# A change to a kernel

A Trainium2 kernel in raw Bass. Each change is traced through the code before it is run; then its result is given, and at the end why.

## The inputs

From the reference program:

~~~python
kernel_name = 'mk_gps_d1_gnn_r8_e12f5e'
~~~

The reference program's inputs, by name, type and shape:

~~~text
x: float32 [1250, 512]
src: int32 [41250]
dst: int32 [41250]
L0_gnn_W_self: float32 [512, 512]
L0_gnn_W_neigh: float32 [512, 512]
L0_gnn_b: float32 [512]
L0_mix_W_qkv: float32 [1536, 512]
L0_mix_b_qkv: float32 [1536]
L0_mix_W_out: float32 [512, 512]
L0_mix_b_out: float32 [512]
L0_ffn_router_w1: float32 [128, 512]
L0_ffn_router_b1: float32 [128]
L0_ffn_router_w2: float32 [8, 128]
L0_ffn_router_b2: float32 [8]
L0_ffn_norm_s_w: float32 [512]
L0_ffn_norm_s_b: float32 [512]
L0_ffn_norm_t_w: float32 [512]
L0_ffn_norm_t_b: float32 [512]
L0_ffn_sp_in_w: float32 [4, 1536, 512]
L0_ffn_sp_in_b: float32 [4, 1536]
L0_ffn_sp_out_w: float32 [4, 512, 512]
L0_ffn_sp_out_b: float32 [4, 512]
L0_ffn_tq_w: float32 [4, 512, 512]
L0_ffn_tq_b: float32 [4, 512]
L0_ffn_tk_w: float32 [4, 512, 512]
L0_ffn_tk_b: float32 [4, 512]
L0_ffn_tv_w: float32 [4, 512, 512]
L0_ffn_tv_b: float32 [4, 512]
L0_ffn_tp_w: float32 [4, 512, 512]
L0_ffn_tp_b: float32 [4, 512]
L0_ffn_cross_in_w: float32 [1536, 512]
L0_ffn_cross_in_b: float32 [1536]
L0_ffn_cross_out_w: float32 [512, 512]
L0_ffn_cross_out_b: float32 [512]
L0_ffn_norm_mlp_w: float32 [512]
L0_ffn_norm_mlp_b: float32 [512]
L0_ffn_mlp_w1: float32 [2048, 512]
L0_ffn_mlp_b1: float32 [2048]
L0_ffn_mlp_w2: float32 [512, 2048]
L0_ffn_mlp_b2: float32 [512]
~~~

## The kernel

This version passes the check below. Parts that the changes do not touch are left out, as marked.

~~~python
import numpy as np
from contextlib import ExitStack
import concourse.bass as bass
from concourse import mybir
F32 = mybir.dt.float32
F32R = mybir.dt.float32r
F16 = mybir.dt.float16
BF16 = mybir.dt.bfloat16
I32 = mybir.dt.int32
ACT = mybir.ActivationFunctionType
ALU = mybir.AluOpType
AX = mybir.AxisListType
NODES, D, HEADS, EXPERTS = 1250, 512, 8, 4
HD = D // HEADS
SCALE = HD ** -0.5
TOK = 125
NT = NODES // TOK
FB = D // 128
NP = 418
TP = 3 * NP
# ... lines 21 to 23 left out
NCH = EDGES // (ET * CH)
EPC = ET * CH
WIN = 32
NW = 40
# ... lines 28 to 31 left out
EPS = 1e-5
MLPQ = 4
BLK = FB * 128
V_GNN, V_MIX, V_MIXO = 0, 4, 16
V_SW, V_SB, V_TW, V_TB = 20, 24, 28, 32
V_CIN, V_COUT, V_MW, V_MB, V_M1, V_M2, V_R1 = 36, 48, 52, 56, 60, 76, 80
NVEC = 81
def slots_of(lengths):
    out = []
# ... lines 41 to 47 stand in the diff
        if SLOTS[k - d] == SLOTS[k]:
            return d
    return None
def since_in_loop(base, length, passes, r):
# ... lines 52 to 58 stand in the diff
AGG_OF, AGG_BANK = [0, 2, 3, 4], [0, 0, 3, 0]
RING = 4
OUT_BANK = 4
T_BANK, T_BANKS = 5, 3
AHEAD = 3
def score_plan(causal):
    plan, at = [], 1
    for n in range(2 * NT):
# ... lines 67 to 80 left out
        at = (at + count) % RING
# ... lines 82 to 84 left out
    for bank, first, n in pieces:
# ... lines 86 to 90 left out
def build(nc, A, out):
    ctx = ExitStack()
    with ctx:
        def sem(name):
            return ctx.enter_context(nc.semaphore(name))
        place = {"end": -(-nc.sbuf_base // 64) * 64}
        def sb(name, shape, dt, pos=None):
            pos = place["end"] if pos is None else pos
            size = 2 if dt in (F16, BF16) else 4
            for s in shape[1:]:
                size *= s
            place["end"] = pos + -(-size // 64) * 64
            assert place["end"] <= nc.sbuf_usable_end, name
            return nc.alloc_sbuf_tensor_at(name, shape, dt, offset=pos)
        ident = sb("ident", [128, 128], F32)
        identb = sb("identb", [128, 128], BF16)
        causal_mask = sb("causal_mask", [TOK, 3 * TOK], BF16)
        vecs = sb("vecs", [128, NVEC], F32)
# ... lines 109 to 112 left out
        w_raw = sb("w_raw", [128, 3, BLK], F32)
        w_hi = sb("w_hi", [128, 3, BLK], F32R)
        w_lo = sb("w_lo", [128, 3, BLK], F32R)
        xa_at = place["end"]
        xa_hi = sb("xa_hi", [128, FB, TP], F32R)
        xa_lo = sb("xa_lo", [128, FB, TP], F32R)
        xb_at = place["end"]
        xb_hi = sb("xb_hi", [128, FB, TP], F32R)
        xb_lo = sb("xb_lo", [128, FB, TP], F32R)
        feat_at = place["end"]
        feat = sb("feat", [128, FB, TP], F32)
        work_at = place["end"]
        tok_a = sb("tok_a", [TOK, NT, D], F32, work_at)
# ... lines 126 to 163 left out
        tok_b = sb("tok_b", [TOK, NT, D], F32, tok_b_at)
# ... lines 165 to 171 left out
        mean_col = sb("mean_col", [TOK, 1], F32)
        pooled = sb("pooled", [128, FB], F32)
        route = sb("route", [1, 64], F32)
# ... lines 175 to 181 stand in the diff
        q_stack = sb("q_stack", [128, 2, TP], F32R, work_at)
        k_hi = sb("k_hi", [128, 2, TP], F32R)
        k_lo = sb("k_lo", [128, 2, TP], F32R)
        v_feat = sb("v_feat", [128, TP], F32)
        v_tok = sb("v_tok", [TOK, NT, 2, 128], F32R)
        probs = sb("probs", [TOK, PROBS, NODES], F32)
        pt_hi = sb("pt_hi", [TOK, PT, 4 * TOK], F32R)
# ... lines 189 to 194 stand in the diff
        d_xt = nc.dram_tensor("d_xt", [2, 128, FB, TP], F32, kind="Internal").ap()
        s_const = sem("s_const")
        s_constv = sem("s_constv")
# ... lines 198 to 201 left out
        s_w_raw = [sem(f"s_w_raw{i}") for i in range(3)]
        s_w_split = sem("s_w_split")
        s_w_hi = sem("s_w_hi")
        s_w_used = sem("s_w_used")
        s_tr = sem("s_tr")
# ... lines 207 to 211 left out
        s_tmp = sem("s_tmp")
# ... lines 213 to 236 left out
        s_mixout = sem("s_mixout")
        s_x1 = sem("s_x1")
        s_st = sem("s_st")
# ... lines 240 to 246 stand in the diff
        s_route = sem("s_route")
        s_route_act = sem("s_route_act")
        s_ld_ev = sem("s_ld_ev")
# ... lines 250 to 268 left out
        s_o_half = sem("s_o_half")
        s_o = sem("s_o")
        s_xc_hi = sem("s_xc_hi")
# ... lines 272 to 295 stand in the diff
        NBATCH = [2 * sum(g + 1 if c else 5 for g in range(5)) for _, _, c in ATT]
        DELAY = [1, 0, 1]
        DELAY_DVE = [0, 0, 0]
# ... lines 299 to 351 left out
        def _(sp):
# ... lines 353 to 357 left out
            def weights(k, slot, ago, source):
                if ago is not None:
                    sp.wait_ge(s_w_split, k - ago + 1)
                sp.dma_start(w_raw[:, slot, :], source).then_inc(s_w_raw[slot], 16)
            def block_of(name, index):
                return A[name][bass.ds(index, 1), :, :].rearrange("o p n -> (o p) n")
# ... lines 364 to 386 left out
            for a, (name, base, _) in enumerate(ATT):
# ... lines 388 to 399 left out
                if a == 0:
                    sp.wait_ge(s_tr_act, 24)
                    sp.wait_ge(s_tmp, 24)
                    sp.dma_start(d_xt[0], f32(xb_hi[:, :, :])).then_inc(s_xt_st, 16)
                    sp.dma_start(d_xt[1], f32(xb_lo[:, :, :])).then_inc(s_xt_st, 16)
# ... lines 405 to 408 left out
                for j in range(4):
                    k = base + 12 + j
                    weights(k, SLOTS[k], since(k), block_of("w_" + name, first + 12 + j))
                if a == 0:
                    sp.wait_ge(s_w_used, base + 12)
# ... lines 414 to 432 stand in the diff
            pool.memset(ident[:, :], 0.0).then_inc(s_const, 1)
            pool.wait_ge(s_const, 1)
            pool.affine_select(out=ident[:, :], in_=ident[:, :], compare_op=ALU.not_equal, fill=1.0, base=0,
# ... lines 436 to 444 left out
            def carry_wait(column=20):
                return pool.tensor_tensor(pool_tick[:, column:column + 1], pool_tick[:, 21:22], pool_tick[:, 22:23], ALU.add)
            pool.memset(pool_tick[:, :], 0.0).then_inc(s_const, 1)
            pool.wait_ge(s_const, 9)
            def split(k, slot, ago, count):
                pool.wait_ge(s_w_raw[slot], 16 * count)
                if ago is not None:
                    pool.wait_ge(s_w_used, k - ago + 1)
                carry_wait()
# ... lines 454 to 459 stand in the diff
            def split_at(k):
                split(k, SLOTS[k], since(k), nth(k))
            def split_loop(base, length, i, r):
                per_pass = sum(x % 3 == r % 3 for x in range(length))
                split(base + length * i + r, r % 3, since_in_loop(base, length, 4, r), nth(base + r) + per_pass * i)
# ... lines 465 to 471 left out
            pool.wait_ge(s_x1, NT)
            pool.memset(mean_col[:, :], 1.0 / NODES).then_inc(s_const, 1)
            pool.iota(expert_no_i[:, :], [[0, 2], [1, EXPERTS]], base=-100, channel_multiplier=0).then_inc(s_const, 1)
            for a, (_, base, causal) in enumerate(ATT):
# ... lines 476 to 478 left out
                def prob(n, i):
                    pool.wait_ge(s_recip, 20 * (4 * a + i) + n + 1)
                    carry_wait(n)
                    p = probs[:, n % PROBS, 0:plan[n][0]]
                    pool.tensor_scalar(p, p, stats[:, n % PROBS, 7:8], 1.0, ALU.mult, ALU.mult).then_inc(s_prob, 1)
                with pool.Fori(0, 3) as i:
                    for n in range(10):
                        prob(n, i)
                    for r in range(3):
                        split_loop(base, 3, i + 1, r)
                    for n in range(10, 20):
                        prob(n, i)
# ... lines 491 to 503 stand in the diff
            flat = lambda ap: ap.rearrange("p (a n) -> p a n", a=3)
            act.wait_ge(s_constv, 2)
            def ln_root(n):
                act.wait_ge(s_ln, 8 * n + 3)
                act.activation(ln_r[:, 1, :], ln_r[:, 0, :], ACT.Sqrt).then_inc(s_ln_sqrt, 1)
            def banks_to_feature(base, targets):
                m = base
                for t0, nt in TB:
                    for f in range(FB):
                        act.wait_ge(s_tr, m + 1)
                        for x, (dst, sc, bi) in enumerate(targets):
                            o = dst[:, f, t0 * TOK:(t0 + nt) * TOK]
                            src = ps[:, 6 + m % 2, 0:nt * TOK]
                            if sc is None:
                                ins = act.activation(o, src, ACT.Copy)
                            else:
                                ins = act.activation(o, src, ACT.Identity, scale=vecs[:, sc + f:sc + f + 1],
                                                     bias=vecs[:, bi + f:bi + f + 1])
                        ins.then_inc(s_tr_act, 1)
                        m += 1
            ln_root(0)
            banks_to_feature(0, [(xa_hi, None, None)])
            act.activation(small[:, 6:7], small[:, 5:6], ACT.Copy).then_inc(s_win_free, 2)
# ... lines 527 to 542 left out
            with act.Fori(0, 4) as i:
                def mix_in(dst, bank, r, s):
                    act.wait_ge(s_w_used, W_MIX + 3 * i + (r + 1))
                    act.activation(flat(dst[:, :]), wide(bank), ACT.Identity,
                                   bias=vecs[:, bass.ds(V_MIX + 4 * r + i, 1)]).then_inc(s, 1)
# ... lines 548 to 568 left out
            for a, (name, base, causal) in enumerate(ATT):
# ... lines 570 to 574 left out
                with act.Fori(0, 4) as i:
                    P = 4 * a + i
                    act.wait_ge(s_w_used, base + 3 * i + 1)
                    for h in range(2):
                        lo = 64 * h
                        act.activation(flat(k_hi[lo:lo + 64, h, :]), ps[lo:lo + 64, 0:3, 0:NP], ACT.Identity,
                                       bias=bias[lo:lo + 64, bass.ds(b0 + i, 1)]).then_inc(s_k_hi, 1)
                    act.wait_ge(s_w_used, base + 3 * i + 2)
                    for h in range(2):
                        lo = 64 * h
                        act.activation(flat(q_stack[lo:lo + 64, h, :]), ps[lo:lo + 64, 3:6, 0:NP], ACT.Identity,
                                       bias=bias[lo:lo + 64, bass.ds(b0 + 4 + i, 1)]).then_inc(s_q_hi, 1)
# ... lines 587 to 594 left out
                    def half_out(g):
# ... lines 596 to 600 left out
                        act.activation(o_half[64 * h:64 * h + 64, :], ps[64 * (1 - h):64 * (1 - h) + 64, OUT_BANK, 0:2 * TOK],
                                       ACT.Copy).then_inc(s_o_half, 1)
                    act.wait_ge(s_w_used, base + 3 * i + 3)
                    v_bias = bias[:, bass.ds(b0 + 8 + i, 1)]
                    act.activation(v_feat[:, 2 * NP:TP], ps[:, 0, 0:NP], ACT.Identity, bias=v_bias)
                    act.activation(v_feat[:, 0:2 * NP].rearrange("p (a n) -> p a n", a=2), ps[:, 6:8, 0:NP],
                                   ACT.Identity, bias=v_bias).then_inc(s_v, 1)
# ... lines 608 to 618 left out
                    for what, m, g, b in order_behind(a, DELAY[a]):
                        if what == "s":
                            exps(m)
                        if what == "t":
                            act.wait_ge(s_pt, BASE_B[a] + nb * i + (m + 1))
                            if m >= PT:
                                act.wait_ge(s_pv, BASE_B[a] + nb * i + (m - PT + 1))
                            act.activation(pt_hi[:, m % PT, :], ps[0:TOK, T_BANK + m % T_BANKS, 0:4 * TOK], ACT.Copy)\
# ... lines 627 to 634 stand in the diff
                        act.wait_ge(s_xt_st, 32)
                        act.wait_ge(s_w_used, base + 12 + j + 1)
                        act.activation(flat(xb_hi[:, j, :]), wide(3 * (j % 2)), ACT.Identity,
                                       bias=sp_vecs[:, 12 + j:13 + j]).then_inc(s_pj_a, 1)
# ... lines 639 to 663 stand in the diff
            flat = lambda ap: ap.rearrange("p (a n) -> p a n", a=3)
            dve.memset(f32(xa_hi[:, :, NODES:TP]), 0.0)
            dve.memset(f32(xa_lo[:, :, NODES:TP]), 0.0)
            dve.memset(small[:, :], 0.0).then_inc(s_constv, 1)
            dve.wait_ge(s_const, 2)
            dve.tensor_copy(identb[:, :], ident[:, :]).then_inc(s_constv, 1)
            def norm(n, src, dst):
                for t in range(NT):
                    ins = dve.bn_stats(ln_stats[:, t, :], src[:, t, :])
                ins.then_inc(s_ln, 1)
                dve.wait_ge(s_ln, 8 * n + 1)
                for t in range(NT):
                    ins = dve.bn_aggr(ln_mv[:, t, :], ln_stats[:, t, :])
                ins.then_inc(s_ln, 1)
                dve.wait_ge(s_ln, 8 * n + 2)
                v, r, q, h = (ln_r[:, x, :] for x in range(4))
                dve.tensor_scalar(v, ln_mv[:, :, 1], EPS, None, ALU.add).then_inc(s_ln, 1)
                dve.wait_ge(s_ln_sqrt, n + 1)
                dve.reciprocal(q, r).then_inc(s_ln, 1)
                dve.wait_ge(s_ln, 8 * n + 4)
                dve.tensor_tensor(h, q, q, ALU.mult).then_inc(s_ln, 1)
                dve.wait_ge(s_ln, 8 * n + 5)
                dve.tensor_tensor(h, h, v, ALU.mult).then_inc(s_ln, 1)
                dve.wait_ge(s_ln, 8 * n + 6)
                dve.tensor_scalar(h, h, -0.5, 1.5, ALU.mult, ALU.add).then_inc(s_ln, 1)
                dve.wait_ge(s_ln, 8 * n + 7)
                dve.tensor_tensor(r, q, h, ALU.mult).then_inc(s_ln, 1)
                dve.wait_ge(s_ln, 8 * n + 8)
                for t in range(NT):
                    dve.tensor_scalar(dst[:, t, :], src[:, t, :], ln_mv[:, t, 0:1], ln_r[:, 1, t:t + 1],
                                      ALU.subtract, ALU.mult).then_inc(s_ln_done, 1)
            def banks_to_feature(base, targets):
                m = base
                for t0, nt in TB:
                    for f in range(FB):
                        dve.wait_ge(s_tr_act, m - GAP[base] + 1)
                        span = slice(t0 * TOK, (t0 + nt) * TOK)
                        src = ps[:, 6 + m % 2, 0:nt * TOK]
                        if targets[0][2] is None:
# ... lines 703 to 709 stand in the diff
                                ins = dve.tensor_scalar(norm_tmp[:, x, 0:nt * TOK], src, vecs[:, sc + f:sc + f + 1],
                                                        vecs[:, bi + f:bi + f + 1], ALU.mult, ALU.add)
                            ins.then_inc(s_tr_dve, 1)
                            dve.wait_ge(s_tr_dve, m - GAP[base] + 1)
                            for x, (hi, lo, sc, bi) in enumerate(targets):
                                ins = dve.tensor_tensor(lo[:, f, span], norm_tmp[:, x, 0:nt * TOK], f32(hi[:, f, span]),
                                                        ALU.subtract)
                                ins.then_inc(s_tmp, 1)
                        m += 1
# ... lines 719 to 865 left out
            for a, (name, base, causal) in enumerate(ATT):
# ... lines 867 to 871 left out
                with dve.Fori(0, 4) as i:
# ... lines 873 to 924 left out
                    for what, m, g, b in order_behind(a, DELAY_DVE[a]):
# ... lines 926 to 928 left out
                        if what == "t":
# ... lines 930 to 936 left out
                            dve.tensor_tensor(pt_lo[:, m % PT, :], ps[0:TOK, T_BANK + m % T_BANKS, 0:4 * TOK],
                                              f32(pt_hi[:, m % PT, :]), ALU.subtract).then_inc(s_pt_lo, 1)
                        if what == "o":
# ... lines 940 to 945 stand in the diff
                        .then_inc(s_xc_lo, 1)
                for j in range(FB):
                    bank = wide(3 * (j % 2))
                    if name == "sp":
                        dve.wait_ge(s_pj_a, j + 1)
                        dve.scalar_tensor_tensor(flat(xb_lo[:, j, :]), bank, sp_vecs[:, 12 + j:13 + j],
                                                 flat(f32(xb_hi[:, j, :])), ALU.add, ALU.subtract).then_inc(s_pj_d, 1)
                    if name == "tp":
                        dve.wait_ge(s_w_used, base + 12 + j + 1)
                        if j:
                            dve.wait_ge(s_pj_d, 4 + 3 * j)
                        dve.scalar_tensor_tensor(flat(proj_tmp[:, :]), bank, tp_vecs[:, 12 + j:13 + j],
                                                 flat(f32(xa_hi[:, j, :])), ALU.add, ALU.add).then_inc(s_pj_d, 1)
                        dve.wait_ge(s_pj_d, 4 + 3 * j + 1)
                        dve.tensor_tensor(proj_tmp[:, :], proj_tmp[:, :], f32(xa_lo[:, j, :]), ALU.add).then_inc(s_pj_d, 1)
# ... lines 961 to 992 stand in the diff
                pe.wait_ge(s_w_split, k + 1)
                parts = ((w_hi, x_hi), (w_hi, x_lo), (w_lo, x_hi))
                for c in range(FB):
                    for n, (w, x) in enumerate(parts):
                        for p in range(3):
                            ins = pe.matmul(ps[:, (bank + p) % 8, 0:NP], w[:, slot, 128 * c:128 * c + 128],
                                            x[:, c, NP * p:NP * p + NP], start=(first and c == 0 and n == 0),
                                            stop=(last and c == FB - 1 and n == 2))
                ins.then_inc(s_w_used, 1)
            def to_feature(base, norm_no, src):
                m = base
                for t0, nt in TB:
                    pe.wait_ge(s_ln_done, NT * norm_no + t0 + nt)
                    for f in range(FB):
                        if m - base >= 2:
                            pe.wait_ge(s_tr_dve, TRD[base] + (m - base) - 1)
                        for t in range(nt):
                            ins = pe.transpose(ps[:, 6 + m % 2, t * TOK:(t + 1) * TOK],
                                               src[:, t0 + t, 128 * f:128 * f + 128], ident[0:TOK, 0:TOK])
                        ins.then_inc(s_tr, 1)
                        m += 1
            def to_nodes(base, readers, read_base):
                for t in range(NT):
                    if t >= 2:
                        pe.wait_ge(readers, read_base + t - 1)
                    for f in range(FB):
                        ins = pe.transpose(ps[0:TOK, 6 + t % 2, 128 * f:128 * f + 128],
                                           feat[:, f, t * TOK:(t + 1) * TOK], ident[:, :])
                    ins.then_inc(s_tr, 1)
# ... lines 1022 to 1136 left out
            for a, (name, base, causal) in enumerate(ATT):
# ... lines 1138 to 1147 left out
                with pe.Fori(0, 4) as i:
# ... lines 1149 to 1188 left out
                    for what, m, g, b in order(a):
# ... lines 1190 to 1202 left out
                        if what == "p":
                            pe.wait_ge(s_pt_lo, BASE_B[a] + nb * i + (m + 1))
                            if b == 0 and g >= 1:
                                pe.wait_ge(s_o, 10 * P + g)
                            for x in range(2):
                                kt = 2 * b + x
                                for part in (pt_hi, pt_lo):
                                    ins = pe.matmul(ps[:, OUT_BANK, 0:2 * TOK], v_tok[:, kt, g // 5, :],
                                                    part[:, m % PT, 2 * TOK * x:2 * TOK * (x + 1)],
                                                    start=(kt == 0 and part is pt_hi),
# ... lines 1213 to 1247 stand in the diff
    g = {k: np.asarray(v) for k, v in inputs.items()}
    def blocks(w):
        o, n = w.shape[-2:]
        w = w.reshape(-1, o // 128, 128, n // 512, 4, 128)
        return w.transpose(0, 1, 3, 5, 4, 2)
    def flat(b):
        return np.ascontiguousarray(b).reshape(-1, 128, BLK)
    def columns(v):
        return np.swapaxes(v.reshape(v.shape[:-1] + (-1, 128)), -1, -2)
    def kqv(w):
        q, k, v = np.split(w, 3, axis=-2)
        return np.concatenate([k, q, v], axis=-2)
    def kqv_b(v):
# ... lines 1261 to 1268 stand in the diff
        "x": np.ascontiguousarray(g["x"]),
        "src": np.ascontiguousarray(g["src"]),
        "dst": np.ascontiguousarray(g["dst"]),
        "w_gnn": flat(np.stack([blocks(g["L0_gnn_W_self"])[0, :, 0], blocks(g["L0_gnn_W_neigh"])[0, :, 0]], axis=1)),
# ... lines 1273 to 1280 stand in the diff
            g[p + "norm_mlp_w"], g[p + "norm_mlp_b"], g[p + "mlp_b1"], g[p + "mlp_b2"], g[p + "router_b1"])], axis=1)),
        "v_sp": np.ascontiguousarray(np.concatenate([columns(kqv_b(g[p + "sp_in_b"])), columns(g[p + "sp_out_b"])], axis=2)),
        "v_tp": np.ascontiguousarray(np.concatenate([columns(g[p + n]) for n in ("tk_b", "tq_b", "tv_b", "tp_b")], axis=2)),
# ... lines 1284 to 1294 left out
~~~

## The check

Each version is built for the chip and then run in the instruction-level simulator with its race detector on. The run must end, and the outputs must be finite and agree with the reference within bounds. A version can fail by a data race, a semaphore race, a deadlock, NaN or inf, wrong values, a read of memory that it has not written, or a refusal by the build. The simulator fills memory that was never written with NaN and refuses most reads of bytes that still belong to an earlier tile. The race detector takes semaphore waits and drains, with what follows from them, as order. Queue order serves between TensorE's matmuls and transposes, except in the row-tile case below; on another engine it does not order a compute instruction's write after an earlier compute instruction's read, whatever the distance. It also counts as data races, when nothing orders them, two engines on one PSUM bank and 32-partition quadrant, reads included; two matmuls from different row tiles of one tiling mode into one bank and quadrant; and two Pool instructions in which different Q7 cores both read or both write the same 16 partitions, the cores being counted from each operand's start partition. A wait on an engine's compute instruction covers its earlier compute instructions. Most reads of SBUF or PSUM bytes last written under another tensor's name are refused, padding included.

## Change 1, to the kernel above

~~~diff
--- before.py
+++ after.py
@@ -41,7 +41,7 @@
     for n in lengths:
         out += [r % 3 for r in range(n)]
     return out
-STRETCH = [8] + [3] * 4 + [4] + ([3] * 4 + [4]) * 3 + [8] * 4
+STRETCH = [8] + [3] * 4 + [4] + ([3] * 4 + [4]) * 3
 SLOTS = slots_of(STRETCH)
 def since(k):
     for d in range(1, k + 1):
@@ -52,7 +52,11 @@
     return min(since(base + length * i + r) for i in range(passes))
 W_GNN, W_MIX, W_MIXO = 0, 8, 20
 W_SP, W_TP, W_CR, W_MLP = 24, 40, 56, 72
-assert len(SLOTS) == W_MLP + 32
+assert len(SLOTS) == W_MLP
+MLP_ORDER = [("up", 0), ("up", 1), ("down", 0), ("up", 2), ("down", 1), ("up", 3), ("down", 2), ("down", 3)]
+MLP_BLOCKS = [(kind, i, r) for kind, i in MLP_ORDER for r in range(4)]
+def block_no(kind, i, r):
+    return MLP_BLOCKS.index((kind, i, r))
 PROBS, PT = 5, 4
 ROUTE_STEPS = 10
 EDGE_KEYS, EDGE_INSIDE, EDGE_BOUNDS, EDGE_DONE = 9, 21, 25, 28
@@ -175,7 +179,6 @@
         expert_no = sb("expert_no", [1, 2 * EXPERTS], F32)
         expert_no_i = sb("expert_no_i", [1, 2 * EXPERTS], I32)
         route_i = sb("route_i", [1, 2], I32)
-        mlp_tmp = sb("mlp_tmp", [128, 2, TP], F32)
         xc_hi = sb("xc_hi", [128, FB, TP], F32R, work_at)
         xc_lo = sb("xc_lo", [128, FB, TP], F32R)
         proj_tmp = sb("proj_tmp", [128, TP], F32)
@@ -189,6 +192,32 @@
         pt_lo = sb("pt_lo", [TOK, PT, 4 * TOK], F32R)
         o_half = sb("o_half", [128, 2 * TOK], F32)
         stats = sb("stats", [TOK, PROBS, 8], F32)
+        oc_hi = sb("oc_hi", [128, FB, TP], F32R, xa_at)
+        oc_lo = sb("oc_lo", [128, FB, TP], F32R)
+        wout_hi = sb("wout_hi", [128, FB, D], F32R, xb_at)
+        wout_lo = sb("wout_lo", [128, FB, D], F32R)
+        tok_z = sb("tok_z", [TOK, NT, D], F32)
+        bias_out = sb("bias_out", [TOK, D], F32)
+        assert place["end"] <= feat_at
+        tok_x = sb("tok_x", [TOK, NT, D], F32, feat_at)
+        post_at = place["end"]
+        h2_hi = sb("h2_hi", [128, FB, TP], F32R, post_at)
+        h2_lo = sb("h2_lo", [128, FB, TP], F32R)
+        down_hi = sb("down_hi", [128, FB, D], F32R)
+        down_lo = sb("down_lo", [128, FB, D], F32R)
+        bend = sb("bend", [128, 4, 4 * TOK], F32)
+        x1_back = sb("x1_back", [TOK, 4, D], F32)
+        bias_down = sb("bias_down", [TOK, D], F32)
+        mlp_tmp = sb("mlp_tmp", [128, 2, TP], F32)
+        end_stats = sb("end_stats", [TOK, NT, 6], F32)
+        end_mv = sb("end_mv", [TOK, NT, 2], F32)
+        end_r = sb("end_r", [TOK, 4, NT], F32)
+        last_hi = sb("last_hi", [128, FB, D], F32R, post_at)
+        last_lo = sb("last_lo", [128, FB, D], F32R)
+        assert place["end"] <= post_at + 4 * FB * TP
+        hid_hi = [sb(f"hid_hi{x}", [128, FB, TP], F32R, at) for x, at in ((0, xa_at), (1, xb_at))]
+        hid_lo = [sb(f"hid_lo{x}", [128, FB, TP], F32R, at + 4 * FB * TP) for x, at in ((0, xa_at), (1, xb_at))]
+        down_w = lambda i: (down_hi, down_lo) if i < 3 else (last_hi, last_lo)
         ps = ctx.enter_context(nc.psum_tensor("ps", [128, 8, 512], F32))
         d_x1 = nc.dram_tensor("d_x1", [TOK, NT, D], F32, kind="Internal").ap()
         d_xn = nc.dram_tensor("d_xn", [TOK, NT, D], F32, kind="Internal").ap()
@@ -240,7 +269,6 @@
         s_st_xn = sem("s_st_xn")
         s_x_again = sem("s_x_again")
         s_xn_back = sem("s_xn_back")
-        s_x1_back = sem("s_x1_back")
         s_xt_st = sem("s_xt_st")
         s_xt_ld = sem("s_xt_ld")
         s_pool_mm = sem("s_pool_mm")
@@ -272,24 +300,38 @@
         s_xc_lo = sem("s_xc_lo")
         s_pj_a = sem("s_pj_a")
         s_pj_d = sem("s_pj_d")
-        s_zero = sem("s_zero")
-        s_b2 = sem("s_b2")
+        s_oc_hi = sem("s_oc_hi")
+        s_oc_lo = sem("s_oc_lo")
+        s_ld_bias = sem("s_ld_bias")
+        s_ld_down = sem("s_ld_down")
+        s_resid = sem("s_resid")
+        s_proj = sem("s_proj")
+        s_sum = sem("s_sum")
+        s_end = sem("s_end")
+        s_end_sqrt = sem("s_end_sqrt")
+        s_z = sem("s_z")
+        s_z_tr = sem("s_z_tr")
+        s_bend = sem("s_bend")
+        s_h2_hi = sem("s_h2_hi")
+        s_h2 = sem("s_h2")
+        s_x1_back = [sem(f"s_x1_back{x}") for x in range(2)]
+        s_base = sem("s_base")
+        s_m_raw = [sem(f"s_m_raw{x}") for x in range(3)]
+        s_m_hi = sem("s_m_hi")
+        s_m_split = sem("s_m_split")
+        s_up = sem("s_up")
+        s_down = sem("s_down")
         s_gelu = sem("s_gelu")
         s_hid_hi = sem("s_hid_hi")
         s_hid = sem("s_hid")
         s_acc = sem("s_acc")
-        s_sum2 = sem("s_sum2")
-        s_final = sem("s_final")
         s_out = sem("s_out")
         f32 = lambda ap: ap.bitcast(F32)
         TR1 = 12
         TR2 = TR1 + NT
         TR3 = TR2 + 12
-        TR4 = TR3 + NT
-        TR5 = TR4 + 12
-        TR6 = TR5 + NT
-        GAP = {0: 0, TR2: NT, TR4: 2 * NT}
-        TRD = {0: 0, TR2: 12, TR4: 24}
+        GAP = {0: 0, TR2: NT}
+        TRD = {0: 0, TR2: 12}
         TB = [(0, 4), (4, 4), (8, 2)]
         ATT = [
             ("sp", W_SP, False), ("tp", W_TP, True), ("cr", W_CR, False)]
@@ -414,19 +456,36 @@
                     sp.wait_ge(s_xt_st, 32)
                     sp.dma_start(f32(xa_hi[:, :, :]), d_xt[0]).then_inc(s_xt_ld, 16)
                     sp.dma_start(f32(xa_lo[:, :, :]), d_xt[1]).then_inc(s_xt_ld, 16)
-            sp.wait_ge(s_w_used, W_MLP)
+            sp.wait_ge(s_w_used, W_CR + 12)
             sp.wait_ge(s_st_xn, 16)
-            sp.dma_start(tok_b[:, :, :], d_xn).then_inc(s_xn_back, 16)
-            with sp.Fori(0, MLPQ) as i:
-                for r in range(8):
-                    weights(W_MLP + 8 * i + r, r % 3, since_in_loop(W_MLP, 8, 4, r), block_of("w_mlp", 8 * i + r))
-            sp.wait_ge(s_tr, TR5)
+            sp.dma_start(tok_z[:, :, :], d_xn).then_inc(s_xn_back, 16)
+            sp.dma_start(bias_out[:, :], A["bias_out"]).then_inc(s_ld_bias, 16)
+            def mlp_weights(n):
+                if n < 3:
+                    sp.wait_ge(s_w_split, W_CR + 16)
+                else:
+                    sp.wait_ge(s_m_split, n - 2)
+                sp.dma_start(w_raw[:, n % 3, :], block_of("w_mlp", n)).then_inc(s_m_raw[n % 3], 16)
+            for n in range(3):
+                mlp_weights(n)
+            sp.wait_ge(s_oc_lo, 3)
             sp.wait_ge(s_st, 16)
-            sp.dma_start(tok_b[:, :, :], d_x1).then_inc(s_x1_back, 16)
+            sp.dma_start(bias_down[:, :], A["bias_down"]).then_inc(s_ld_down, 16)
+            for x in range(2):
+                sp.dma_start(x1_back[:, 2 * x:2 * x + 2, :], d_x1[:, 2 * x:2 * x + 2, :]).then_inc(s_x1_back[x], 16)
+            for n in range(3, 8):
+                mlp_weights(n)
+                if n < 6:
+                    x = n - 1
+                    sp.wait_ge(s_base, 4 * (x - 1))
+                    sp.dma_start(x1_back[:, x % 2 * 2:x % 2 * 2 + 2, :], d_x1[:, 2 * x:2 * x + 2, :])\
+                        .then_inc(s_x1_back[x % 2], 16)
+            for n in range(8, len(MLP_BLOCKS)):
+                mlp_weights(n)
             out_dram = out.rearrange("(t p) d -> p t d", p=TOK)
             for t in range(0, NT, 2):
-                sp.wait_ge(s_final, t + 2)
-                sp.dma_start(out_dram[:, t:t + 2, :], tok_b[:, t:t + 2, :]).then_inc(s_out, 16)
+                sp.wait_ge(s_acc, 3 * NT + t + 2)
+                sp.dma_start(out_dram[:, t:t + 2, :], tok_x[:, t:t + 2, :]).then_inc(s_out, 16)
             sp.wait_ge(s_out, 16 * NT // 2)
         @block.gpsimd
         def _(pool):
@@ -454,6 +513,15 @@
                 pool.tensor_copy(w_hi[:, slot, :], w_raw[:, slot, :]).then_inc(s_w_hi, 1)
                 pool.wait_ge(s_w_hi, k + 1)
                 pool.tensor_tensor(w_lo[:, slot, :], w_raw[:, slot, :], f32(w_hi[:, slot, :]), ALU.subtract)\
+                    .then_inc(s_w_split, 1)
+            def split_out(j):
+                k = W_CR + 12 + j
+                pool.wait_ge(s_w_raw[SLOTS[k]], 16 * nth(k))
+                pool.wait_ge(s_w_used, W_CR + 12)
+                carry_wait()
+                pool.tensor_copy(wout_hi[:, j, :], w_raw[:, SLOTS[k], :]).then_inc(s_w_hi, 1)
+                pool.wait_ge(s_w_hi, k + 1)
+                pool.tensor_tensor(wout_lo[:, j, :], w_raw[:, SLOTS[k], :], f32(wout_hi[:, j, :]), ALU.subtract)\
                     .then_inc(s_w_split, 1)
             def nth(k):
                 return SLOTS[:k + 1].count(SLOTS[k])
@@ -491,13 +559,50 @@
                 for n in range(10):
                     prob(n, 3)
                 for j in range(3):
-                    split_at(base + 12 + j)
+                    split_out(j) if a == 2 else split_at(base + 12 + j)
                 for n in range(10, 20):
                     prob(n, 3)
-                split_at(base + 15)
-            with pool.Fori(0, MLPQ) as i:
-                for r in range(8):
-                    split_loop(W_MLP, 8, i, r)
+                split_out(3) if a == 2 else split_at(base + 15)
+            pool.wait_ge(s_xn_back, 16)
+            pool.wait_ge(s_ld_bias, 16)
+            for t in range(NT):
+                pool.tensor_tensor(tok_z[:, t, :], tok_z[:, t, :], bias_out[:, :], ALU.add).then_inc(s_resid, 1)
+            def split_mlp(n):
+                kind, i, r = MLP_BLOCKS[n]
+                pool.wait_ge(s_m_raw[n % 3], 16 * (n // 3 + 1))
+                if kind == "up":
+                    q = 4 * i + r
+                    hi, lo = w_hi[:, q % 3, :], w_lo[:, q % 3, :]
+                    if q >= 3:
+                        pool.wait_ge(s_up, q - 2)
+                else:
+                    hi, lo = (w[:, r, :] for w in down_w(i))
+                    if r == 0 and i in (1, 2):
+                        pool.wait_ge(s_down, NT * i)
+                    if r == 0 and i == 3:
+                        pool.wait_ge(s_up, 16)
+                pool.tensor_copy(hi, w_raw[:, n % 3, :]).then_inc(s_m_hi, 1)
+                pool.wait_ge(s_m_hi, n + 1)
+                pool.tensor_tensor(lo, w_raw[:, n % 3, :], f32(hi), ALU.subtract).then_inc(s_m_split, 1)
+            for n in range(3):
+                split_mlp(n)
+            for m in range(12):
+                t0, nt = TB[m // FB]
+                span = slice(t0 * TOK, (t0 + nt) * TOK)
+                pool.wait_ge(s_bend, m + 1)
+                pool.tensor_copy(h2_hi[:, m % FB, span], bend[:, m % 4, 0:nt * TOK]).then_inc(s_h2_hi, 1)
+            pool.wait_ge(s_ld_down, 16)
+            for n in range(3, 8):
+                split_mlp(n)
+                for t in (2 * n - 6, 2 * n - 5):
+                    x = t // 2
+                    pool.wait_ge(s_x1_back[x % 2], 16 * (x // 2 + 1))
+                    pool.wait_ge(s_z, t + 1)
+                    pool.tensor_tensor(tok_x[:, t, :], tok_x[:, t, :], x1_back[:, t % 4, :], ALU.add).then_inc(s_base, 1)
+                    pool.wait_ge(s_base, 2 * t + 1)
+                    pool.tensor_tensor(tok_x[:, t, :], tok_x[:, t, :], bias_down[:, :], ALU.add).then_inc(s_base, 1)
+            for n in range(8, len(MLP_BLOCKS)):
+                split_mlp(n)
         @block.scalar
         def _(act):
             wide = lambda b: ps[:, b:b + 3, 0:NP]
@@ -627,8 +732,13 @@
                                 .then_inc(s_pt_hi, 1)
                         if what == "o":
                             half_out(g)
+                act.wait_ge(s_o, 40 * (a + 1))
+                if name == "cr":
+                    for p in range(3):
+                        act.activation(oc_hi[:, :, NP * p:NP * p + NP], feat[:, :, NP * p:NP * p + NP], ACT.Copy)\
+                            .then_inc(s_oc_hi, 1)
+                    continue
                 for j in range(FB):
-                    act.wait_ge(s_o, 40 * (a + 1))
                     act.activation(xc_hi[:, j, :], feat[:, j, :], ACT.Copy).then_inc(s_xc_hi, 1)
                 for j in range(FB):
                     if name == "sp":
@@ -639,25 +749,32 @@
                     elif name == "tp":
                         act.wait_ge(s_pj_d, 4 + 3 * j + 2)
                         act.activation(xa_hi[:, j, :], proj_tmp[:, :], ACT.Copy).then_inc(s_pj_a, 1)
-                    else:
-                        act.wait_ge(s_w_used, base + 12 + j + 1)
-                        act.wait_ge(s_xc_lo, 4 * (a + 1))
-                        act.activation(flat(feat[:, j, :]), wide(3 * (j % 2)), ACT.Identity,
-                                       bias=vecs[:, V_COUT + j:V_COUT + j + 1]).then_inc(s_pj_a, 1)
-            ln_root(3)
-            banks_to_feature(TR4, [(xa_hi, V_MW, V_MB)])
-            act.wait_ge(s_zero, 1)
-            for j in range(FB):
-                act.activation(feat[:, j, :], feat[:, j, :], ACT.Identity, bias=vecs[:, V_M2 + j:V_M2 + j + 1])\
-                    .then_inc(s_b2, 1)
-            with act.Fori(0, MLPQ) as i:
-                for r in range(4):
-                    act.wait_ge(s_w_used, W_MLP + 8 * i + (r + 1))
-                    if r >= 2:
-                        act.wait_ge(s_hid, 4 * i + (r - 1))
-                    act.activation(flat(mlp_tmp[:, r % 2, :]), wide(3 * (r % 2)), ACT.Gelu,
-                                   bias=vecs[:, bass.ds(V_M1 + 4 * i + r, 1)]).then_inc(s_gelu, 1)
-                act.wait_ge(s_hid, 4 * i + 4)
+            def root(b):
+                t0, nt = TB[b]
+                act.wait_ge(s_end, 8 * b + 3)
+                act.activation(end_r[:, 1, t0:t0 + nt], end_r[:, 0, t0:t0 + nt], ACT.Sqrt).then_inc(s_end_sqrt, 1)
+            def bends(b):
+                nt = TB[b][1]
+                for f in range(FB):
+                    m = FB * b + f
+                    act.wait_ge(s_z_tr, m + 1)
+                    if m >= 4:
+                        act.wait_ge(s_h2, m - 3)
+                    act.activation(bend[:, m % 4, 0:nt * TOK], ps[:, 4 + m % 2, 0:nt * TOK], ACT.Identity,
+                                   scale=vecs[:, V_MW + f:V_MW + f + 1], bias=vecs[:, V_MB + f:V_MB + f + 1])\
+                        .then_inc(s_bend, 1)
+            root(0)
+            bends(0)
+            root(1)
+            root(2)
+            bends(1)
+            bends(2)
+            for q in range(4 * MLPQ):
+                act.wait_ge(s_up, q + 1)
+                if q >= 2:
+                    act.wait_ge(s_hid, q - 1)
+                act.activation(flat(mlp_tmp[:, q % 2, :]), wide(3 * (q % 2)), ACT.Gelu,
+                               bias=vecs[:, V_M1 + q:V_M1 + q + 1]).then_inc(s_gelu, 1)
         @block.vector
         def _(dve):
             wide = lambda b: ps[:, b:b + 3, 0:NP]
@@ -703,7 +820,7 @@
                             hi, lo = targets[0][:2]
                             dve.tensor_tensor(lo[:, f, span], src, f32(hi[:, f, span]), ALU.subtract).then_inc(s_tr_dve, 1)
                         else:
-                            written = {TR2: 0, TR4: 24}[base] + len(targets) * (m - base)
+                            written = len(targets) * (m - base)
                             if written:
                                 dve.wait_ge(s_tmp, written)
                             for x, (hi, lo, sc, bi) in enumerate(targets):
@@ -940,6 +1057,13 @@
                             out_tiles(g)
                     while late:
                         recip(late.pop(0)[0])
+                if name == "cr":
+                    for p in range(3):
+                        dve.wait_ge(s_oc_hi, p + 1)
+                        cols = slice(NP * p, NP * p + NP)
+                        dve.tensor_tensor(oc_lo[:, :, cols], feat[:, :, cols], f32(oc_hi[:, :, cols]), ALU.subtract)\
+                            .then_inc(s_oc_lo, 1)
+                    continue
                 for j in range(FB):
                     dve.wait_ge(s_xc_hi, 4 * a + j + 1)
                     dve.tensor_tensor(xc_lo[:, j, :], feat[:, j, :], f32(xc_hi[:, j, :]), ALU.subtract)\
@@ -961,32 +1085,84 @@
                         dve.wait_ge(s_pj_a, 4 + j + 1)
                         dve.tensor_tensor(xa_lo[:, j, :], proj_tmp[:, :], f32(xa_hi[:, j, :]), ALU.subtract)\
                             .then_inc(s_pj_d, 1)
-            dve.wait_ge(s_xn_back, 16)
-            for t in range(NT):
-                dve.wait_ge(s_tr, TR3 + t + 1)
-                dve.tensor_tensor(tok_a[:, t, :], ps[0:TOK, 6 + t % 2, :], tok_b[:, t, :], ALU.add).then_inc(s_x1, 1)
-            dve.memset(feat[:, :, :], 0.0).then_inc(s_zero, 1)
-            dve.wait_ge(s_x1, 2 * NT)
-            norm(3, tok_a, tok_b)
-            banks_to_feature(TR4, [(xa_hi, xa_lo, V_MW, V_MB)])
-            dve.wait_ge(s_b2, FB)
-            with dve.Fori(0, MLPQ) as i:
-                for r in range(4):
-                    dve.wait_ge(s_gelu, 4 * i + (r + 1))
-                    dve.tensor_copy(xb_hi[:, r, :], mlp_tmp[:, r % 2, :]).then_inc(s_hid_hi, 1)
-                    dve.wait_ge(s_hid_hi, 4 * i + (r + 1))
-                    dve.tensor_tensor(xb_lo[:, r, :], mlp_tmp[:, r % 2, :], f32(xb_hi[:, r, :]), ALU.subtract)\
-                        .then_inc(s_hid, 1)
-                for r in range(4):
-                    dve.wait_ge(s_w_used, W_MLP + 8 * i + (4 + r + 1))
-                    f = flat(feat[:, r, :])
-                    dve.tensor_tensor(f, wide(3 * (r % 2)), f, ALU.add).then_inc(s_acc, 1)
-            dve.wait_ge(s_x1_back, 16)
-            for t in range(NT):
-                dve.wait_ge(s_tr, TR5 + t + 1)
-                dve.tensor_tensor(tok_a[:, t, :], ps[0:TOK, 6 + t % 2, :], tok_a[:, t, :], ALU.add).then_inc(s_sum2, 1)
-                dve.wait_ge(s_sum2, t + 1)
-                dve.tensor_tensor(tok_b[:, t, :], tok_a[:, t, :], tok_b[:, t, :], ALU.add).then_inc(s_final, 1)
+            dve.memset(f32(h2_hi[:, :, NODES:TP]), 0.0)
+            dve.memset(f32(h2_lo[:, :, NODES:TP]), 0.0)
+            def summed(t):
+                dve.wait_ge(s_proj, t + 1)
+                dve.wait_ge(s_resid, t + 1)
+                dve.tensor_tensor(tok_x[:, t, :], ps[0:TOK, 6 + t % 2, :], tok_z[:, t, :], ALU.add).then_inc(s_sum, 1)
+                dve.wait_ge(s_sum, t + 1)
+                ins = dve.bn_stats(end_stats[:, t, :], tok_x[:, t, :])
+                if t + 1 in [t0 + nt for t0, nt in TB]:
+                    ins.then_inc(s_end, 1)
+            def spread(b):
+                t0, nt = TB[b]
+                dve.wait_ge(s_end, 8 * b + 1)
+                for t in range(t0, t0 + nt):
+                    ins = dve.bn_aggr(end_mv[:, t, :], end_stats[:, t, :])
+                ins.then_inc(s_end, 1)
+                dve.wait_ge(s_end, 8 * b + 2)
+                dve.tensor_scalar(end_r[:, 0, t0:t0 + nt], end_mv[:, t0:t0 + nt, 1], EPS, None, ALU.add).then_inc(s_end, 1)
+            def scaled(b):
+                t0, nt = TB[b]
+                v, r, q, h = (end_r[:, x, t0:t0 + nt] for x in range(4))
+                dve.wait_ge(s_end_sqrt, b + 1)
+                dve.reciprocal(q, r).then_inc(s_end, 1)
+                dve.wait_ge(s_end, 8 * b + 4)
+                dve.tensor_tensor(h, q, q, ALU.mult).then_inc(s_end, 1)
+                dve.wait_ge(s_end, 8 * b + 5)
+                dve.tensor_tensor(h, h, v, ALU.mult).then_inc(s_end, 1)
+                dve.wait_ge(s_end, 8 * b + 6)
+                dve.tensor_scalar(h, h, -0.5, 1.5, ALU.mult, ALU.add).then_inc(s_end, 1)
+                dve.wait_ge(s_end, 8 * b + 7)
+                dve.tensor_tensor(r, q, h, ALU.mult).then_inc(s_end, 1)
+                dve.wait_ge(s_end, 8 * b + 8)
+                for t in range(t0, t0 + nt):
+                    dve.tensor_scalar(tok_z[:, t, :], tok_x[:, t, :], end_mv[:, t, 0:1], end_r[:, 1, t:t + 1],
+                                      ALU.subtract, ALU.mult).then_inc(s_z, 1)
+            def rest(b):
+                t0, nt = TB[b]
+                span = slice(t0 * TOK, (t0 + nt) * TOK)
+                for f in range(FB):
+                    m = FB * b + f
+                    dve.wait_ge(s_h2_hi, m + 1)
+                    dve.tensor_tensor(h2_lo[:, f, span], bend[:, m % 4, 0:nt * TOK], f32(h2_hi[:, f, span]), ALU.subtract)\
+                        .then_inc(s_h2, 1)
+            dve.wait_ge(s_oc_lo, 3)
+            for t in range(4):
+                summed(t)
+            spread(0)
+            summed(4)
+            scaled(0)
+            for t in range(5, 8):
+                summed(t)
+            spread(1)
+            summed(8)
+            scaled(1)
+            summed(9)
+            spread(2)
+            rest(0)
+            scaled(2)
+            rest(1)
+            rest(2)
+            for kind, i in MLP_ORDER:
+                if kind == "up":
+                    for r in range(4):
+                        q = 4 * i + r
+                        if r == 0 and i >= 2:
+                            dve.wait_ge(s_down, NT * (i - 1))
+                        dve.wait_ge(s_gelu, q + 1)
+                        dve.tensor_copy(hid_hi[i % 2][:, r, :], mlp_tmp[:, q % 2, :]).then_inc(s_hid_hi, 1)
+                        dve.wait_ge(s_hid_hi, q + 1)
+                        dve.tensor_tensor(hid_lo[i % 2][:, r, :], mlp_tmp[:, q % 2, :], f32(hid_hi[i % 2][:, r, :]),
+                                          ALU.subtract).then_inc(s_hid, 1)
+                else:
+                    for t in range(NT):
+                        dve.wait_ge(s_down, NT * i + t + 1)
+                        if i == 0:
+                            dve.wait_ge(s_base, 2 * t + 2)
+                        dve.tensor_tensor(tok_x[:, t, :], ps[0:TOK, 6 + t % 2, :], tok_x[:, t, :], ALU.add)\
+                            .then_inc(s_acc, 1)
         @block.tensor
         def _(pe):
             def linear(k, slot, x_hi, x_lo, bank, first=True, last=True):
@@ -1213,35 +1389,86 @@
                                                     stop=(kt == kts - 1 and part is pt_lo))
                             ins.then_inc(s_pv, 1)
                     pe.wait_ge(s_o, 10 * P + 10)
+                if name == "cr":
+                    break
                 pe.wait_ge(s_xc_lo, 4 * (a + 1))
                 for j in range(FB):
                     if j >= 2:
                         if name == "sp":
                             pe.wait_ge(s_pj_d, j - 1)
-                        elif name == "tp":
+                        else:
                             pe.wait_ge(s_pj_d, 4 + 3 * (j - 2) + 1)
+                    linear(base + 12 + j, SLOTS[base + 12 + j], xc_hi, xc_lo, 3 * (j % 2))
+            def rows_by(bank, x_hi, x_lo, t, hi, lo):
+                for c in range(FB):
+                    for n, (x, w) in enumerate(((x_hi, hi), (x_hi, lo), (x_lo, hi))):
+                        ins = pe.matmul(ps[0:TOK, bank, :], x[:, c, t * TOK:(t + 1) * TOK], w[:, c, :],
+                                        start=(c == 0 and n == 0), stop=(c == FB - 1 and n == 2))
+                return ins
+            def proj(t):
+                if t in (0, 3, 6):
+                    pe.wait_ge(s_oc_lo, t // 3 + 1)
+                if t >= 2:
+                    pe.wait_ge(s_sum, t - 1)
+                rows_by(6 + t % 2, oc_hi, oc_lo, t, wout_hi, wout_lo).then_inc(s_proj, 1)
+            def turn(b):
+                t0, nt = TB[b]
+                pe.wait_ge(s_z, t0 + nt)
+                for f in range(FB):
+                    m = FB * b + f
+                    if m >= 2:
+                        pe.wait_ge(s_bend, m - 1)
+                    for t in range(nt):
+                        ins = pe.transpose(ps[:, 4 + m % 2, t * TOK:(t + 1) * TOK], tok_z[:, t0 + t, 128 * f:128 * f + 128],
+                                           ident[0:TOK, 0:TOK])
+                    ins.then_inc(s_z_tr, 1)
+            def up(q, p):
+                for c in range(FB):
+                    for n, (w, x) in enumerate(((w_hi, h2_hi), (w_hi, h2_lo), (w_lo, h2_hi))):
+                        ins = pe.matmul(ps[:, 3 * (q % 2) + p, 0:NP], w[:, q % 3, 128 * c:128 * c + 128],
+                                        x[:, c, NP * p:NP * p + NP], start=(c == 0 and n == 0),
+                                        stop=(c == FB - 1 and n == 2))
+                return ins
+            pe.wait_ge(s_w_split, W_CR + 16)
+            for t in range(7):
+                proj(t)
+            turn(0)
+            for t in range(7, NT):
+                proj(t)
+            turn(1)
+            pe.wait_ge(s_m_split, 2)
+            pe.wait_ge(s_h2, 4)
+            up(0, 0)
+            up(1, 0)
+            turn(2)
+            pe.wait_ge(s_h2, 8)
+            up(0, 1)
+            pe.wait_ge(s_bend, 12)
+            up(1, 1)
+            pe.wait_ge(s_h2, 12)
+            up(0, 2).then_inc(s_up, 1)
+            up(1, 2).then_inc(s_up, 1)
+            for kind, i in MLP_ORDER:
+                if kind == "up":
+                    for r in range(4):
+                        q = 4 * i + r
+                        if q < 2:
+                            continue
+                        pe.wait_ge(s_m_split, block_no(kind, i, r) + 1)
+                        pe.wait_ge(s_gelu, q - 1)
+                        for p in range(3):
+                            ins = up(q, p)
+                        ins.then_inc(s_up, 1)
+                else:
+                    pe.wait_ge(s_m_split, block_no(kind, i, 3) + 1)
+                    pe.wait_ge(s_hid, 4 * i + 4)
+                    for t in range(NT):
+                        u = NT * i + t
+                        if u >= 2:
+                            pe.wait_ge(s_acc, u - 1)
                         else:
-                            pe.wait_ge(s_pj_a, 8 + j - 1)
-                    linear(base + 12 + j, SLOTS[base + 12 + j], xc_hi, xc_lo, 3 * (j % 2))
-            pe.wait_ge(s_pj_a, 12)
-            to_nodes(TR3, s_x1, NT)
-            to_feature(TR4, 3, tok_b)
-            pe.wait_ge(s_tmp, 36)
-            with pe.Fori(0, MLPQ) as i:
-                for r in range(4):
-                    if r >= 2:
-                        pe.wait_ge(s_gelu, 4 * i + (r - 1))
-                    linear(W_MLP + 8 * i + r, r % 3, xa_hi, xa_lo, 3 * (r % 2))
-                for r in range(4):
-                    if r < 2:
-                        pe.wait_ge(s_gelu, 4 * i + (r + 3))
-                    else:
-                        pe.wait_ge(s_acc, 4 * i + (r - 1))
-                    if r == 0:
-                        pe.wait_ge(s_hid, 4 * i + 4)
-                    linear(W_MLP + 8 * i + 4 + r, (4 + r) % 3, xb_hi, xb_lo, 3 * (r % 2))
-                pe.wait_ge(s_acc, 4 * i + 4)
-            to_nodes(TR5, s_sum2, 0)
+                            pe.wait_ge(s_sum, NT)
+                        rows_by(6 + t % 2, hid_hi[i % 2], hid_lo[i % 2], t, *down_w(i)).then_inc(s_down, 1)
 def kernel(**inputs):
     import concourse.bacc as bacc
     from concourse.bass_utils import run_bass_kernel_spmd
@@ -1261,8 +1488,10 @@
         q, k, w = np.split(v, 3, axis=-1)
         return np.concatenate([k, q, w], axis=-1)
     p = "L0_ffn_"
-    w1 = blocks(g[p + "mlp_w1"])[0, :, 0].reshape(MLPQ, 4, 128, 4, 128)
-    w2 = blocks(g[p + "mlp_w2"])[0].transpose(1, 0, 2, 3, 4)
+    w1 = blocks(g[p + "mlp_w1"])[0, :, 0].reshape(4 * MLPQ, 128, BLK)
+    w2 = g[p + "mlp_w2"].T.reshape(4 * MLPQ, 128, D)
+    w_mlp = np.stack([(w1 if kind == "up" else w2)[4 * i + r] for kind, i, r in MLP_BLOCKS])
+    across = lambda v: np.ascontiguousarray(np.broadcast_to(v, (TOK, D)))
     experts = lambda qkv, o: np.ascontiguousarray(np.concatenate([qkv, o], axis=1)).reshape(-1, 128, BLK)
     e4 = lambda w: blocks(w).reshape(EXPERTS, -1, 128, BLK)
     arrays = {
@@ -1273,8 +1502,10 @@
         "w_mix": flat(blocks(np.concatenate([kqv(g["L0_mix_W_qkv"]), g["L0_mix_W_out"]]))),
         "w_sp": experts(e4(kqv(g[p + "sp_in_w"])), e4(g[p + "sp_out_w"])),
         "w_tp": experts(e4(np.concatenate([g[p + "tk_w"], g[p + "tq_w"], g[p + "tv_w"]], axis=1)), e4(g[p + "tp_w"])),
-        "w_cr": flat(blocks(np.concatenate([kqv(g[p + "cross_in_w"]), g[p + "cross_out_w"]]))),
-        "w_mlp": flat(np.concatenate([w1, w2], axis=1)),
+        "w_cr": np.concatenate([flat(blocks(kqv(g[p + "cross_in_w"]))), g[p + "cross_out_w"].T.reshape(FB, 128, D)]),
+        "w_mlp": w_mlp,
+        "bias_out": across(g[p + "cross_out_b"]),
+        "bias_down": across(g[p + "mlp_b2"]),
         "vecs": np.ascontiguousarray(np.concatenate([columns(v) for v in (
             g["L0_gnn_b"], kqv_b(g["L0_mix_b_qkv"]), g["L0_mix_b_out"], g[p + "norm_s_w"], g[p + "norm_s_b"],
             g[p + "norm_t_w"], g[p + "norm_t_b"], kqv_b(g[p + "cross_in_b"]), g[p + "cross_out_b"],
~~~

### Trace

1. The diff in order.
 - `STRETCH` loses its MLP stretch; `MLP_ORDER`, `MLP_BLOCKS` and `block_no` arrive.
 - `mlp_tmp` moves. New overlays: `oc_*` on xa, `wout_*`/`tok_z`/`bias_out` on xb, `tok_x` on feat, the `h2_*` group at `post_at`, `last_*` over it, `hid_*` on xa/xb.
 - Five semaphores go and 24 come; `GAP`/`TRD` shrink.
 - SP: new loads and output stores. Pool: `split_out`, bias adds, `split_mlp`, h2 copies, base sums. ACT: `oc_hi`, `root`, `bends`, Gelu. DVE: `oc_lo`, `summed`, `spread`, `scaled`, `rest`, hid, accumulation. PE: `proj`, `turn`, `up`, down by rows.
 - Host: `w_cr`, `w_mlp` and the two broadcast biases.

2. Space. A [128,4,1254] fp32 tile is 20064 bytes, padded to 20096. On xb: 8192+8192+20480+2048 = 38912, under 40192. `tok_x` is 20480, so `post_at` is `work_at`+384. From there: h2 40192, down 16384, bend 8000, x1_back 8192, bias_down 2048, mlp_tmp 10048, end tiles 256+128+192, ending at `work_at`+85824. The attention set ends near `work_at`+87680, so nothing grows. `last_hi`/`last_lo` take 16384 of the 20064 of `h2_hi`. `hid_lo` ends at 40128, inside its pair. Offset 20064 is a multiple of 4, as the Trainium skill's operand alignment rule asks for fp32.

3. Are the overlaid bytes free? `oc_hi` overwrites xa after `act.wait_ge(s_o, 40 * (a + 1))` = 120, past every cr linear. `split_out` and the `tok_z` load wait `s_w_used` 68, the last q/k/v linear, past those over xb. The last pass's Pool wait cannot block, since the ten `prob` calls before it already need that pass's projections. DVE's h2 memsets follow `s_oc_hi` 3, behind the attention consumers. `x1_back` and `bias_down` loads wait `s_oc_lo` 3. `tok_x` spills 384 bytes past feat into retired q_stack bytes; DVE also waits `s_oc_lo` 3 before it.

4. Projection columns. `proj` waits `s_oc_lo` at t = 0, 3, 6 for 1, 2, 3. Tiles 0-2 need columns below 375 (<418), 3-5 below 750 (<836), and 6 needs 875, in the third piece. Banks 6/7 alternate under `s_sum >= t-1`. The output is 512 fp32, one bank. Weights wait `s_w_split` 72, reached by `split_out(3)` without any PE progress beyond attention.

5. Does interleaving scramble `s_end`? t=3 gives 1, spread(0) gives 3, scaled(0) runs 4 to 8. t=7 gives 9, spread(1) gives 11, scaled(1) 16. t=9 gives 17, spread(2) 19, scaled(2) 24. `summed(4)` and `summed(8)` add none. Each matches 8b+k, and ACT's roots wait 3, 11, 19.

6. Can the tail lock up? PE proj(6) needs `s_sum` 5, and DVE runs summed(4) before scaled(0), so turn(0) gets `s_z` 4. ACT bends(0) needs no `s_h2`. DVE then takes 5-9 with root(1) free after bends(0); summed(9) needs proj(9), which precedes turn(1). ACT root(2) waits 19 from spread(2), before rest(0). bends(1) needs `s_h2` 1..4 from rest(0), whose `s_h2_hi` Pool gives after three splits. turn(2) needs scaled(2), after rest(0). bends(2) needs `s_h2` 5..8 from rest(1). The chain moves throughout.

7. Bend and transpose rings. For m=4 ACT waits `s_h2` 1, which covers both Pool's and DVE's read of slot 0; m=11 waits 8. PE reuses bank 4+m%2 at `s_bend >= m-1`. The early `up(0,0)`/`up(1,0)` use banks 0 and 3; `up(0,1)` bank 1; `up(1,1)` bank 4 only after `s_bend` 12; `up(1,2)` bank 5 likewise. Columns 0-417 need four tokens tiles (`s_h2` 4), up to 836 need seven (`s_h2` 8), the rest `s_h2` 12. Padding 1250-1253 is written by DVE under the h2 names before `s_h2`.

8. MLP weights. Up blocks are n=0-7, 12-15, 20-23; down 8-11, 16-19, 24-27, 28-31. SP n=3 waits `s_m_split` 1 before slot 0 is rewritten. Pool q=3 waits `s_up` 1, q=8 waits 6, q=15 waits 13: exactly q-3 finished. Down 1 waits `s_down` 10, down 2 waits 20; down 3 lands on h2 bytes after `s_up` 16. At n=15 Pool needs `s_up` 9, so q=8 after down 0, which needs only 12 splits: available. DVE's down 0 needs `s_base` up to 20, finished at n=7.

9. `x1_back` halves: x=2 waits `s_base` 4, x=3 waits 8, x=4 waits 12; Pool expects 16, 16, 32, 32, 48. SP issues `mlp_weights(n)` before each such wait and Pool splits n before the sums, so no cycle. Each load on a half follows Pool's wait on the earlier one, so sixteens do not mix. Pool's first `tok_x` update waits `s_z` t+1, covering DVE's normalising read; its second waits `s_base` 2t+1.

10. Hidden buffers. hid0 is first written after `s_gelu` 1, which follows `s_up` 1 and all projections and turns, so oc is done. hid1 at q=4 lies over wout/tok_z/bias_out, all read earlier. i=2 and i=3 wait `s_down` 10 and 20. mlp_tmp reuse waits `s_hid` q-1; up banks wait `s_gelu` q-1; down banks wait `s_acc` u-1, and u=0,1 wait `s_sum` 10. DVE rereading `tok_x` in down 3, t=0 follows `s_down` 31, behind `s_acc` 29, covering write 21.

11. Arithmetic. The transposed `cross_out_w` puts input features on partitions with 512 outputs moving; so does w2, indexed 4i+r, like Gelu block q. tok_x = projection + xn + bias_out, normalised into tok_z; then x1, bias_down and four partial products are added, as the removed code did. Output waits `s_acc` 30+t+2. GpSimd operands are SBUF only, and PSUM is read by ACT and DVE only.

12. `carry_wait` is absent from `split_mlp`. Is an order lost? Its explicit waits on `s_m_raw`, `s_up`/`s_down` and `s_m_hi` cover the reads and writes; `carry_wait` touches only pool_tick. Its definition shows no data dependency for the weights. The 256 semaphores on the core, of which some are reserved, leave room for 19 more beside the printed list, though some declarations are left out.

13. No fault follows. The riskiest access is `up(1,1)` writing bank 4 after ACT's bend reads, closed by `pe.wait_ge(s_bend, 12)`; next is `last_hi` over `h2_hi`, closed by `pool.wait_ge(s_up, 16)`. The forecast is a pass, with residual risk in the omitted lines.

Verdict before the run: it passes the check (chance of passing: 86 in 100).

### Result

The version passed the check. It also gave the right result on a Trainium2 chip.

## Why change 1 passed

A near version failed with a data race:

~~~text
RaceCondition: Single-core race (core 0)
WRITE(tok_x_146) without proper synchronization with prior op WRITE(h2_hi_133) which is Pool instruction #729, but this WRITE is only synchronized with Pool instructions through #722.
Prior Instruction I-1590 :  PL TensorCopy wait:S[s_bend]>=1 out=[dt.float32r@h2_hi_133_set:[[5016, 128], [1, 500]]] in=[dt.float32@bend_137_set:[[2000, 128], [1, 500]]]  update:S[s_h2_hi]++1
Current Instruction I-6291 : DVE TensorTensor wait:S[s_resid]>=10 out=[dt.float32@tok_x_146_set+4608:[[5120, 125], [1, 512]]] in=[dt.float32@ps_set+3584:[[4096, 125], [1, 512]], dt.float32@tok_z_131_set+4608:[[5120, 125], [1, 512]]] op=AluOpType.add  update:S[s_sum]++1
~~~

From that version to this one:

~~~diff
--- before.py
+++ after.py
@@ -200,5 +200,7 @@
         bias_out = sb("bias_out", [TOK, D], F32)
         assert place["end"] <= feat_at
-        h2_hi = sb("h2_hi", [128, FB, TP], F32R, work_at)
+        tok_x = sb("tok_x", [TOK, NT, D], F32, feat_at)
+        post_at = place["end"]
+        h2_hi = sb("h2_hi", [128, FB, TP], F32R, post_at)
         h2_lo = sb("h2_lo", [128, FB, TP], F32R)
         down_hi = sb("down_hi", [128, FB, D], F32R)
@@ -211,8 +213,7 @@
         end_mv = sb("end_mv", [TOK, NT, 2], F32)
         end_r = sb("end_r", [TOK, 4, NT], F32)
-        last_hi = sb("last_hi", [128, FB, D], F32R, work_at)
+        last_hi = sb("last_hi", [128, FB, D], F32R, post_at)
         last_lo = sb("last_lo", [128, FB, D], F32R)
-        tok_x = sb("tok_x", [TOK, NT, D], F32, feat_at)
-        assert place["end"] <= work_at + 4 * FB * TP
+        assert place["end"] <= post_at + 4 * FB * TP
         hid_hi = [sb(f"hid_hi{x}", [128, FB, TP], F32R, at) for x, at in ((0, xa_at), (1, xb_at))]
         hid_lo = [sb(f"hid_lo{x}", [128, FB, TP], F32R, at + 4 * FB * TP) for x, at in ((0, xa_at), (1, xb_at))]
~~~

The fragile place is the byte layout where feat ends. `feat` holds 4·1254·4 = 20064 bytes per partition, padded to 20096, so `work_at` is `feat_at` + 20096. `tok_x` needs 10·512·4 = 20480 bytes and runs 384 bytes past `work_at`. Here `post_at = place["end"]` stands right after `tok_x` and `h2_hi` starts there, so the two share no byte.

The near version put `h2_hi` at `work_at`. Tile 9 of `tok_x` covers bytes 18432 to 20479, and its last 384 bytes were then columns 0 to 95 of `h2_hi` block 0. The message names this pair: the DVE add at `tok_x` offset 4608 = 9·512, and the Pool copy of 500 elements at the start of `h2_hi` after `s_bend` 1. DVE runs `summed(9)` before `rest(0)`, its first wait on `s_h2_hi`, so it had seen Pool only through #722 while the copy is #729. That order is unchanged here; the separate address removes the conflict.

The rule comes from the code's allocator and the message: overlaid tensors alive together need disjoint bytes. Ordering the two writes would not have been enough, since `h2_hi` feeds the up products while `tok_x` is still being accumulated. A chip run of the near version: not run.

The trace in hindsight. Step 2 decided it, with `tok_x` at 20480 bytes and "so `post_at` is `work_at`+384". Step 3 added that the 384-byte spill lands in retired q_stack bytes. The recount agrees: the post set ends at `work_at` + 85824 against 87680 for attention, 5 semaphores leave and 24 arrive, and the `s_end`, `s_base` and `s_up` values match. Step 13 ranked the bank 4 reuse and `last_hi` as the riskiest accesses, whereas the near run failed at the `tok_x`/`h2_hi` border, which the trace had measured but not ranked. Steps 12 and 13 leaned on omitted lines, for the semaphore total and the remaining risk; the build, simulator and chip passes settle those doubts for this version.

To carry over. When a new tensor is placed by fixed offset over an older one, compare their padded sizes in bytes, and start the next overlay at or past the end of the new one if the new one and the next overlay are alive together.
